# A change to a kernel

A Trainium2 kernel in raw Bass. Each change is traced through the code before it is run; then its result is given, and at the end why.

## The inputs

From the reference program:

~~~python
kernel_name = 'mk_pixart_seq_d2_seqx_r4_1ea5ff'
~~~

The reference program's inputs, by name, type and shape:

~~~text
x: float32 [4, 512, 256]
cond_1024: float32 [4, 256]
ctx_768: float32 [4, 64, 192]
L0_xcond_n1_w: float32 [256, 512]
L0_xcond_n1_b: float32 [512]
L0_xcond_n2_w: float32 [256, 512]
L0_xcond_n2_b: float32 [512]
L0_xcond_n3_w: float32 [256, 512]
L0_xcond_n3_b: float32 [512]
L0_xcond_q1: float32 [256, 1024]
L0_xcond_k1: float32 [256, 1024]
L0_xcond_v1: float32 [256, 1024]
L0_xcond_o1_w: float32 [1024, 256]
L0_xcond_o1_b: float32 [256]
L0_xcond_q2: float32 [256, 1024]
L0_xcond_k2: float32 [192, 1024]
L0_xcond_v2: float32 [192, 1024]
L0_xcond_o2_w: float32 [1024, 256]
L0_xcond_o2_b: float32 [256]
L0_xcond_ff_w1: float32 [256, 2048]
L0_xcond_ff_b1: float32 [2048]
L0_xcond_ff_w2: float32 [1024, 256]
L0_xcond_ff_b2: float32 [256]
L1_xcond_ln1_w: float32 [256]
L1_xcond_ln1_b: float32 [256]
L1_xcond_g1_w: float32 [256, 256]
L1_xcond_g1_b: float32 [256]
L1_xcond_b1_w: float32 [256, 256]
L1_xcond_b1_b: float32 [256]
L1_xcond_ln2_w: float32 [256]
L1_xcond_ln2_b: float32 [256]
L1_xcond_g2_w: float32 [256, 256]
L1_xcond_g2_b: float32 [256]
L1_xcond_b2_w: float32 [256, 256]
L1_xcond_b2_b: float32 [256]
L1_xcond_sa_wq: float32 [256, 1024]
L1_xcond_sa_wkv: float32 [256, 2048]
L1_xcond_sa_wo: float32 [1024, 256]
L1_xcond_sa_bo: float32 [256]
L1_xcond_ca_lnc_w: float32 [192]
L1_xcond_ca_lnc_b: float32 [192]
L1_xcond_ca_wq: float32 [256, 1024]
L1_xcond_ca_wkv: float32 [192, 2048]
L1_xcond_ca_wo: float32 [1024, 256]
L1_xcond_ca_bo: float32 [256]
L1_xcond_ff_w1: float32 [256, 1024]
L1_xcond_ff_b1: float32 [1024]
L1_xcond_ff_w2: float32 [1024, 256]
L1_xcond_ff_b2: float32 [256]
~~~

## The kernel

This version passes the check below. Parts that the changes do not touch are left out, as marked.

~~~python
import concourse.bass as bass
import numpy as np
from concourse import mybir
from contextlib import ExitStack
F32 = mybir.dt.float32
F32R = mybir.dt.float32r
ALU = mybir.AluOpType
ACT = mybir.ActivationFunctionType
AX = mybir.AxisListType
B, N, D = 4, 512, 256
H, DH = 16, 64
J, DC = 64, 192
P = 128
TT = N // P
KT = D // P
HP = H // 2
CP = DC // 2
JT = N // P
TILES = 2 * TT
FT = 4 * D // P
LNS = 5
EPS = 1e-5
SCALE = DH ** -0.5
SUBLAYERS = ["self0", "cross0", "ff0", "self1", "cross1", "ff1"]
LN_OF = [0, 1, 2, 3, 3, 4]
PAIR = 2
JOBS = [(k, which) for k in range(6) for which in range(PAIR)]
SCORE_BANKS = [0, 1, 2, 3]
OUT_BANKS = [1, 2, 3, 2]
OUT_READ = {0: 0, 1: 1, 2: 4, 3: 3}
TRANSPOSE_BANKS = [4, 5]
O_BANK = 6
PROJ_BANK = 7
def build(nc, a, out):
    ctx = ExitStack()
    nc.disable_value_cache = True
    def sb(name, shape, dtype=F32):
        return ctx.enter_context(nc.sbuf_tensor(name, shape, dtype))
    def split(name, shape):
        return [sb(f"{name}_{part}", shape, F32R) for part in ("high", "low")]
    def sem(name):
        return ctx.enter_context(nc.semaphore(name))
# ... lines 43 to 87 left out
    q_stack = [sb(f"q_stack{i}", [P, 2, N], F32R) for i in range(2)]
    k_stack = [sb(f"k_stack{i}", [P, 2, N], F32R) for i in range(2)]
    k_high = [sb(f"k_high{i}", [P, N], F32R) for i in range(2)]
    v_s = [sb(f"v_s{i}", [P, JT, P]) for i in range(2)]
    o_whole = [t[:, :, :].rearrange("p j d -> p (j d)") for t in v_s]
# ... lines 93 to 96 left out
    bank = [ctx.enter_context(nc.psum_tensor(f"bank{i}", [P, 512], F32)) for i in range(8)]
# ... lines 98 to 110 left out
    def nth(k, which, b):
        return b * 6 + (2 * k - 5 * which)
    class Signals:
        pass
    sig = []
    for k, name in enumerate(SUBLAYERS):
# ... lines 117 to 126 left out
        else:
# ... lines 128 to 146 left out
            if k in (0, 3):
                s.k_proj = sem(f"{name}_k_proj")
                s.q_high = sem(f"{name}_q_high")
                s.k_high = sem(f"{name}_k_high")
                s.k_crossed = sem(f"{name}_k_crossed")
            else:
                s.shifted = sem(f"{name}_shifted")
# ... lines 154 to 162 left out
    OWN, OTHER = [slice(0, DH), slice(DH, P)], [slice(DH, P), slice(0, DH)]
    SWAP = [i ^ 1 for i in range(32)]
    block = ctx.enter_context(nc.Block())
    CONSTS = [(ident, "ident"), (cond_t, "cond_t"), (ada_w, "ada_w"), (ada_vec, "ada_vec"),
# ... lines 167 to 169 left out
    def full(t):
        return t[tuple(slice(None) for _ in t.shape)]
    @block.sync
    def _(sp):
        def load_pair(k, slot, s):
            if k in (0, 3):
                sp.dma_start(w_qkv[slot][:, :, :, :], a[f"w_qkv{k // 3}"][s, :, :, :, :])\
                    .then_inc(sig[k].w[slot], 16)
            else:
                sp.dma_start(w_xq[slot][:, :, :], a[f"w_xq{k // 3}"][s, :, :, :])\
                    .then_inc(sig[k].w[slot], 16)
        def load_kv(k, slot, s):
            sp.dma_start(w_xkv[slot][:, :, :, :], a[f"w_xkv{k // 3}"][s, :, :, :, :])\
                .then_inc(sig[k].w_kv[slot], 16)
        def load_x(which, b):
            sp.dma_start(xs[which][:, :, :], a["x"][b, :, :].rearrange("(t p) d -> p t d", p=P))\
                .then_inc(x_arrived[which], 16)
# ... lines 187 to 196 left out
        def load_w_out(k):
            sp.dma_start(w_out[:, :, :], a[f"w_out{k}"]).then_inc(w_out_in, 16)
        load_w_out(0)
        sp.dma_start(w_ff[2][:, :, :], a["w_ff0"]).then_inc(w_ff_in, 16)
        for first_b in range(0, B, PAIR):
            for k, which in JOBS:
                b = first_b + which
                if k in (0, 1, 3, 4):
# ... lines 205 to 213 left out
                    nxt = k if which == 0 else (k + 3) % 6
                    if not (k >= 3 and b == B - 1):
                        for u in range(2):
                            sp.wait_ge(used, (b * HP + HP - 1 + u) * each)
                            load_pair(nxt, u, u)
                            if cross:
                                sp.wait_ge(sig[k].v_proj, b * HP + HP - 1 + u)
                                load_kv(nxt, u, u)
                if which == 0 and not (k == 5 and b + PAIR > B - 1):
                    sp.wait_ge(w_out_split, (first_b // PAIR * 6 + k + 1) * 8)
                    load_w_out((k + 1) % 6)
                if (k, which) == (3, 0):
                    sp.wait_ge(sig[2].up, (first_b + PAIR) * FT)
                    sp.dma_start(w_ff[5], a["w_ff1"]).then_inc(w_ff_in, 16)
                if (k, which) == (0, 0) and first_b:
                    sp.wait_ge(sig[5].up, first_b * FT)
                    sp.dma_start(w_ff[2][:, :, :], a["w_ff0"]).then_inc(w_ff_in, 16)
# ... lines 231 to 239 left out
    def _(pool):
# ... lines 241 to 254 left out
        def norm_std(k, which, b):
            pool.wait_ge(row_stats, nth(k, which, b) * 8 + 8)
            pool.tensor_tensor(rstd[:, :, :], mv[:, :, 1:2], eps[:, :, :], ALU.add)\
                .then_inc(row_rstd, 1)
            pool.wait_ge(row_rstd, nth(k, which, b) * 2 + 1)
            pool.tensor_tensor(rstd[:, :, :], rstd[:, :, :], half[:, :, :], ALU.pow)\
                .then_inc(row_rstd, 1)
        def add_bias(k, which, b):
            x = xs[which]
            pool.wait_ge(normed, nth(k, which, b) * TT + TT)
            for t in range(TT):
                pool.tensor_tensor(x[:, t, :], x[:, t, :], out_bias[:, k, :], ALU.add)\
                    .then_inc(biased, 1)
        def round_to(high, raw):
            nothing = zero[:, 0:1]
            if len(raw.shape) == 3:
                nothing = nothing.unsqueeze(2)
            return pool.tensor_tensor(high, raw, nothing.to_broadcast(list(raw.shape)), ALU.add)
        def split_pair(k, g, par, second, fresh=False):
# ... lines 274 to 287 left out
        def split_w_out(k, pp, c):
            pool.wait_ge(w_out_in, pp * 96 + (k + 1) * 16)
            if k:
                pool.wait_ge(out_proj_done, nth(k, 0, pp * PAIR) * TT)
            tiles = slice(c * 2, c * 2 + 2) if isinstance(c, int) else bass.ds(c * 2, 2)
            raw, *part = (t[:, tiles, :] for t in (w_out, *w_out_parts))
            round_to(part[0], raw).then_inc(w_out_split, 1)
            pool.wait_ge(w_out_split, pp * 48 + c * 2 + (8 * k + 1))
            pool.tensor_tensor(part[1], raw, part[0], ALU.subtract).then_inc(w_out_split, 1)
        def rotate(k, par, n, g):
            s = sig[k]
            pool.wait_ge(s.q_rot if n == 0 else s.k_rot, g * 2 + 2)
            at = 2 * (n if k == 3 else par)
            pool.tensor_tensor(rot[:, at + 1, :], rot[:, at + 1, :], rope_sin[:, :], ALU.mult)\
                .then_inc(s.pool, 1)
            pool.wait_ge(s.pool, g * 2 + (1 + n) if k == 3 else g + 1)
            dst = rot[:, 2 * n, :] if k == 3 else q_t[par][:, :]
            done = s.q if k == 4 else s.q_sum if n == 0 else s.k_sum
            pool.tensor_tensor(dst, rot[:, at, :], rot[:, at + 1, :], ALU.add).then_inc(done, 1)
        def rotate_pair(k, g, par):
            if k in (3, 4):
                rotate(k, par, 0, g)
            if k == 3:
                rotate(k, par, 1, g)
        def low_of_inner(s, m, g, tmp):
            pool.tensor_tensor(inner_parts[1][:, m, :], tmp, inner_parts[0][:, m, :], ALU.subtract)\
                .then_inc(s.inner, 1)
        def o_low(k, sx, g, par):
            pool.wait_ge(sig[k].o_high, g * 2 + 2)
            low_of_inner(sig[k], sx, g, o_whole[par])
        def first_splits(nxt, which_pair):
            if nxt and nxt[0] % 3 != 2:
                k, which, b = nxt
                if not which_pair:
                    split_pair(k, b * HP, 0, False, which == 0)
                else:
                    split_pair(k, b * HP + 1, 1, True, which == 0)
        def self_attention(job, nxt, pp):
            k, which, b = job
            g = b * HP
            rotate_pair(k, g + 1, 1)
            split_pair(k, g + 2, 0, False)
            if nxt:
                norm_std(*nxt)
            rotate_pair(k, g + 2, 0)
            split_pair(k, g + 3, 1, True)
            with pool.Fori(0, 2) as i:
                for u in range(2):
                    rotate_pair(k, b * HP + i * 2 + (u + 3), 1 - u)
                    split_pair(k, b * HP + i * 2 + (u + 4), u, u == 1)
                    if which == 0:
                        split_w_out(k, pp, i * 2 + u)
            rotate_pair(k, g + 7, 1)
            first_splits(nxt, 0)
            first_splits(nxt, 1)
            if nxt:
                add_bias(*nxt)
# ... lines 345 to 368 left out
        def feed_forward(job, nxt, pp):
            k, which, b = job
            if nxt:
                norm_std(*nxt)
            if which == 0:
                for c in range(4):
                    split_w_out(k, pp, c)
            first_splits(nxt, 0)
            first_splits(nxt, 1)
            if nxt:
                add_bias(*nxt)
# ... lines 380 to 393 left out
    def over_pairs(eng, b, body, end):
        body(0, b * HP, 0, True, False)
        with eng.Fori(0, 3) as i:
            body(i * 2 + 1, b * HP + i * 2 + 1, 1, False, False)
            body(i * 2 + 2, b * HP + i * 2 + 2, 0, False, False)
        body(HP - 1, b * HP + (HP - 1), 1, False, True)
        end(b * HP + HP)
    def over_cross_pairs(eng, b, body, end):
        body(0, b * HP, 0, True, False, True)
        with eng.Fori(0, 2) as i:
            for u in range(2):
                body(i * 2 + (u + 1), b * HP + i * 2 + (u + 1), 1 - u, False, False, True)
        body(5, b * HP + 5, 1, False, False, True)
        body(6, b * HP + 6, 0, False, False, False)
        body(7, b * HP + 7, 1, False, True, False)
        end(b * HP + HP)
    def over_jobs(eng, begin, start, run, finish):
        with eng.Fori(0, B // PAIR) as pp:
            jobs = [(k, which, pp * PAIR + which) for k, which in JOBS]
            begin(*jobs[0])
            start(*jobs[0])
            for n, job in enumerate(jobs):
                nxt = jobs[n + 1] if n + 1 < len(jobs) else None
                run(job, nxt, jobs[n - 1] if n else None)
                if nxt:
                    start(*nxt)
                finish(*job)
    @block.tensor
    def _(pe):
        mm = pe.matmul
        PRODUCTS = ((0, 0), (0, 1), (1, 0))
        def mm_parts(to, terms):
            n = len(terms) * len(PRODUCTS)
            for i, (lhs, rhs) in enumerate(terms):
                for j, (x, y) in enumerate(PRODUCTS):
                    at = i * len(PRODUCTS) + j
                    ins = mm(to, lhs[x], rhs[y], start=(at == 0), stop=(at == n - 1))
            return ins
# ... lines 432 to 444 left out
        def norm_turn(k, which, b, c):
            for t in range(TT):
                if c == 0:
                    pe.wait_ge(normed, nth(k, which, b) * TT + (t + 1))
                ins = pe.transpose(bank[TRANSPOSE_BANKS[c]][:, t * P:t * P + P],
                                   xn[:, t, c * P:c * P + P], ident[:, :])
            ins.then_inc(turned, 1)
        def h_ready(k, b):
            if k % 3 == 2:
                pe.wait_ge(sig[k].h0, b + 1)
                pe.wait_ge(sig[k].h1, b + 1)
            else:
                pe.wait_ge(sig[k].h1, b * 4 + 4)
        def out_free(prev, banks):
            if prev:
                tiles = max(OUT_READ[i] for i in banks)
                if tiles:
                    pe.wait_ge(x_updated, nth(*prev) * TT + tiles)
        def out_proj(k, which, b):
            s = sig[k]
            pe.wait_ge(w_out_split, (b - which) * 24 + (8 * k + 8))
            pe.wait_ge(s.inner, b * HP + (HP if k % 3 != 1 else HP + 2))
            for t in range(TT):
                if t == 3:
                    pe.wait_ge(x_updated, nth(k, which, b) * TT + 2)
                tokens = slice(t * P, t * P + P)
                mm_parts(bank[OUT_BANKS[t]][:, 0:D],
                         [([x[:, kt, tokens] for x in inner_parts], [w[:, kt, :] for w in w_out_parts])
                          for kt in range(HP)]).then_inc(out_proj_done, 1)
        def project(s, par, n, h, to, done):
            mm_parts(bank[to][:, :], [([w[:, n, kt, :] for w in w_qk_parts[par]],
                                       [x[:, kt, :] for x in h]) for kt in range(KT)])\
                .then_inc(done, 1)
        def project_v(s, par, to=PROJ_BANK):
            for t in range(JT):
                for kt in range(KT):
                    ins = mm(bank[to][:, t * P:t * P + P], h_t[:, kt, t * P:t * P + P],
                             w_qkv[par][:, 2, kt, :], start=(kt == 0), stop=(kt == KT - 1))
            ins.then_inc(s.v_proj, 1)
        def self_start(k, which, b):
            s, h = sig[k], h_parts
            h_ready(k, b)
            pe.wait_ge(s.w_split, b * (2 * HP) + 2)
            project(s, 0, 0, h, PROJ_BANK, s.q_proj)
            project(s, 0, 1, h, TRANSPOSE_BANKS[0], s.k_proj)
            project_v(s, 0, TRANSPOSE_BANKS[1])
        def self_attention(job, nxt, prev):
            k, which, b = job
            s, h = sig[k], h_parts
            def read(done, rotated, g):
                if k == 3:
                    pe.wait_ge(rotated, g * 2 + 2)
                else:
                    pe.wait_ge(done, g + 1)
            def score(t, g, par, first):
                h, it = divmod(t, TT)
                if not (first and t < 4):
                    pe.wait_ge(s.exp, g * TILES + (t - 3))
                else:
                    out_free(prev, [SCORE_BANKS[t]])
                to, q = bank[SCORE_BANKS[t % 4]][:, :], q_stack[par][:, h, it * P:it * P + P]
                mm(to, q_stack[par][OWN[h], h, it * P:it * P + P], k_high[par][OWN[h], :],
                   start=True, stop=False)
                mm(to, q, k_stack[par][:, h, :], start=False, stop=True).then_inc(s.scores, 1)
            def turn(t, g, first):
                pe.wait_ge(s.probs, g * TILES + (t + 1))
                if not (first and t < 2):
                    pe.wait_ge(s.probs_t, g * TILES + (t - 1))
                elif t == 1:
                    pe.wait_ge(s.v, g + 1)
                for jt in range(JT):
                    ins = pe.transpose(bank[TRANSPOSE_BANKS[t % 2]][:, jt * P:jt * P + P],
                                       probs[:, t % 4, jt * P:jt * P + P], ident[:, :])
                ins.then_inc(s.probs_turned, 1)
            def weigh(g, par):
                pe.wait_ge(s.probs_t, g * TILES)
                pe.wait_ge(s.v, g)
                for jt in range(JT):
                    for h in range(2):
                        ins = mm(bank[O_BANK][DH * h:DH * h + DH, :],
                                 v_s[par][:, jt, DH * h:DH * h + DH], probs_t[:, h, jt, :],
                                 start=(jt == 0), stop=(jt == JT - 1))
                ins.then_inc(s.o, 1)
            def body(sx, g, par, first, last):
                pe.wait_ge(s.q, g + 1)
                pe.wait_ge(s.k, g + 1)
                pe.wait_ge(s.k_crossed, g + 1)
                for t in range(4):
                    score(t, g, par, first)
                if not last:
                    pe.wait_ge(s.w_split, g * 2 + 4)
                    pe.wait_ge(s.v, g + 1)
                    project(s, 1 - par, 0, h, PROJ_BANK, s.q_proj)
                if not first:
                    weigh(g, 1 - par)
                for t in range(TILES):
                    turn(t, g, first)
                    if t == 1 and not last:
                        if not first:
                            pe.wait_ge(s.inner, g)
                        project(s, 1 - par, 1, h, O_BANK, s.k_proj)
                    if t + 4 < TILES:
                        score(t + 4, g, par, first)
                    if last:
                        continue
                    if t == 4:
                        read(s.q, s.q_rot if k == 3 else None, g + 1)
                        project_v(s, 1 - par)
            def end(g):
                if nxt:
                    for c in range(KT):
                        pe.wait_ge(s.probs_t, g * TILES - 1 + c)
                        norm_turn(*nxt, c)
                weigh(g, 1)
            over_pairs(pe, b, body, end)
        def front_q(k, which, g, par, to=PROJ_BANK, first=False):
            s, h = sig[k], h_parts
            pe.wait_ge(s.w_split, g * 2 + 2)
            if not first:
                pe.wait_ge(s.q_rot if k == 4 else s.q, g * 2 if k == 4 else g)
            mm_parts(bank[to][:, :], [([w[:, kt, :] for w in w_xq_parts[par]],
                                       [x[:, kt, :] for x in h]) for kt in range(KT)])\
                .then_inc(s.q_proj, 1)
        def front_kv(k, which, g, par, second, first=False):
            s, c = sig[k], k // 3
            pe.wait_ge(s.w_kv[par], g * 8 + (8 if second else 16))
            if not first:
                pe.wait_ge(s.v, g)
                pe.wait_ge(s.k, g)
            for kt in range(2):
                mm(bank[0][:, 0:J], w_xkv[par][:, 0, kt, :], ctx_b[which][:, c, kt, :],
                   start=(kt == 0), stop=(kt == 1))
            for h in range(2):
                for kt in range(2):
                    ins = mm(bank[0][J * h:J * h + J, J + DH * h:J + DH * h + DH],
                             ctx_b[which][:, c, kt, :], w_xkv[par][:, 1, kt, DH * h:DH * h + DH],
                             start=(kt == 0), stop=(kt == 1))
            ins.then_inc(s.v_proj, 1)
        def cross_start(k, which, b):
            h_ready(k, b)
            front_q(k, which, b * HP, 0, first=True)
            front_kv(k, which, b * HP, 0, False, first=True)
            front_q(k, which, b * HP + 1, 1, TRANSPOSE_BANKS[0], first=True)
        def cross_attention(job, nxt, prev):
            k, which, b = job
            s = sig[k]
            def score(g, par):
                pe.wait_ge(s.q, g + 1)
                pe.wait_ge(s.k, g + 1)
                for it in range(TT):
                    ins = mm(bank[1 + par][:, it * P:it * P + P], q_t[par][:, it * P:it * P + P],
                             k_diag[par][:, :], start=True, stop=True)
                ins.then_inc(s.scores, 1)
            def turn(g, par):
                pe.wait_ge(s.probs, g + 1)
                for it in range(TT):
                    ins = pe.transpose(bank[TRANSPOSE_BANKS[par]][:, it * P:it * P + P],
                                       probs[:, 2 * par, it * P:it * P + P], ident[:, :])
                ins.then_inc(s.probs_turned, 1)
            def weigh(g, par):
                pe.wait_ge(s.probs_t, g + 1)
                pe.wait_ge(s.v, g + 1)
                mm(bank[O_BANK][:, :], v_diag[par][:, :], probs_t[:, par, 0, :],
                   start=True, stop=True).then_inc(s.o, 1)
            def body(sx, g, par, first, last, ahead):
                if first:
                    out_free(prev, [1])
                score(g, par)
                if not first:
                    turn(g - 1, 1 - par)
                if first:
                    out_free(prev, [2])
                if not last:
                    front_kv(k, which, g + 1, 1 - par, not par)
                if ahead:
                    front_q(k, which, g + 2, par)
                if not first:
                    weigh(g - 1, 1 - par)
            def end(g):
                turn(g - 1, 1)
                if nxt:
                    norm_turn(*nxt, 0)
                    pe.wait_ge(s.probs_t, g)
                    norm_turn(*nxt, 1)
                weigh(g - 1, 1)
            over_cross_pairs(pe, b, body, end)
        def feed_forward(job, nxt, prev):
            k, which, b = job
            s = sig[k]
            free = s.gated if k == 2 else s.gelu
            pe.wait_ge(w_ff_in, (b - which) * 16 + (16 if k == 2 else 32))
            for m in range(FT):
                banks = [m % 2, 3 - m % 2]
                if m < 2:
                    out_free(prev, banks if k == 2 or m == 1 else banks[:1])
                else:
                    pe.wait_ge(free, b * FT + (m - 1))
                halves = (m, FT + m) if k == 2 else (m,)
                for to, col in zip(banks, halves):
                    for kt in range(KT):
                        ins = mm(bank[to][:, :], w_ff[k][:, kt, col * P:col * P + P],
                                 h_t[:, kt, :], start=(kt == 0), stop=(kt == KT - 1))
                ins.then_inc(s.up, 1)
            if nxt:
                for c in range(KT):
                    norm_turn(*nxt, c)
        def begin(k, which, b):
            for c in range(KT):
                norm_turn(k, which, b, c)
        setup()
        over_jobs(pe, begin,
                  lambda k, which, b: (self_start, cross_start, lambda *_: h_ready(k, b))[k % 3]
                  (k, which, b),
                  lambda job, nxt, prev: (self_attention, cross_attention, feed_forward)[job[0] % 3]
                  (job, nxt, prev), out_proj)
    @block.scalar
    def _(act):
        def h_out(k, which, b):
            s = sig[k]
            act.wait_ge(turned, nth(k, which, b) * KT + 1)
            act.activation(h_t[:, 0, :], bank[TRANSPOSE_BANKS[0]][:, :], ACT.Identity,
                           bias=coef_b[which][:, LN_OF[k], 1, 0:1],
                           scale=coef_b[which][:, LN_OF[k], 0, 0:1]).then_inc(s.h0, 1)
            if k % 3 != 2:
                act.wait_ge(s.h0, b * 2 + 1)
                act.activation(h_parts[0][:, 0, :], h_t[:, 0, :], ACT.Copy).then_inc(s.h0, 1)
        def q_high(k, g, par, n, src):
            s = sig[k]
            if k == 3:
                act.wait_ge(s.q_sum if n == 0 else s.k_sum, g + 1)
                src = rot[:, 2 * n, :]
            else:
                act.wait_ge(s.q_proj if n == 0 else s.k_proj, g + 1)
                src = bank[src][:, :]
            if n == 0:
                for h in range(2):
                    ins = act.activation(q_stack[par][OWN[h], h, :], src[OWN[h], :], ACT.Copy,
                                         scale=SCALE)
                ins.then_inc(s.q_high, 1)
            else:
                act.activation(k_high[par][:, :], src, ACT.Copy).then_inc(s.k_high, 1)
                if k == 3:
                    for h in range(2):
                        ins = act.activation(k_stack[par][OTHER[h], h, :], src[OWN[h], :], ACT.Copy)
                    ins.then_inc(s.k_crossed, 1)
        def v_out(k, g, par, src=PROJ_BANK):
            act.wait_ge(sig[k].v_proj, g + 1)
            act.activation(v_s[par][:, :, :], bank[src][:, :], ACT.Copy).then_inc(sig[k].v, 1)
        def self_start(k, which, b):
            q_high(k, b * HP, 0, 0, PROJ_BANK)
            q_high(k, b * HP, 0, 1, TRANSPOSE_BANKS[0])
            v_out(k, b * HP, 0, TRANSPOSE_BANKS[1])
        def self_attention(job, nxt):
            k, which, b = job
            s = sig[k]
            def exp(t, g):
                act.wait_ge(s.neg_max, g * TILES + (t + 1))
                act.activation(probs[:, t % 4, :], bank[SCORE_BANKS[t % 4]][:, :], ACT.Exp,
                               bias=neg_max[:, t:t + 1], scale=1.0, accum_out=sums[:, t:t + 1])\
                    .then_inc(s.exp, 1)
            def turned_out(t, g):
                h, it = divmod(t, TT)
                act.wait_ge(s.probs_turned, g * TILES + (t + 1))
                act.activation(probs_t[:, h, :, it * P:it * P + P],
                               bank[TRANSPOSE_BANKS[t % 2]][:, :].rearrange("p (j i) -> p j i", j=JT),
                               ACT.Copy).then_inc(s.probs_t, 1)
            def o_high(sx, g):
                act.wait_ge(s.o, g)
                act.activation(inner_parts[0][:, sx, :], bank[O_BANK][:, :], ACT.Copy)\
                    .then_inc(s.o_high, 1)
            def body(sx, g, par, first, last):
                for t in range(4):
                    exp(t, g)
                if k == 0 and not last:
                    q_high(k, g + 1, 1 - par, 0, PROJ_BANK)
                if not first:
                    o_high(sx - 1, g)
                for t in range(TILES):
                    turned_out(t, g)
                    if t == 0:
                        exp(4, g)
                    if not last:
                        if k == 3 and t == 1:
                            q_high(k, g + 1, 1 - par, 0, PROJ_BANK)
                        if t == (1 if k == 0 else 4):
                            q_high(k, g + 1, 1 - par, 1, O_BANK)
                        if t == 6:
                            v_out(k, g + 1, 1 - par)
                    if 2 <= t <= 4:
                        exp(t + 3, g)
            def end(g):
                if nxt:
                    h_out(*nxt)
                o_high(HP - 1, g)
            over_pairs(act, b, body, end)
        def q_out(k, g, par, src=PROJ_BANK):
            if k == 1:
                act.wait_ge(sig[k].q_proj, g + 1)
                act.activation(q_t[par][:, :], bank[src][:, :], ACT.Copy).then_inc(sig[k].q, 1)
        def ctx_v_out(k, g, par):
            act.wait_ge(sig[k].v_proj, g + 1)
            act.wait_ge(sig[k].k, g + 1)
            for h in range(2):
                r = slice(J * h, J * h + J)
                ins = act.activation(v_diag[par][r, DH * h:DH * h + DH],
                                     bank[0][r, J + DH * h:J + DH * h + DH], ACT.Copy)
            ins.then_inc(sig[k].v, 1)
        def cross_start(k, which, b):
            q_out(k, b * HP, 0)
            ctx_v_out(k, b * HP, 0)
            q_out(k, b * HP + 1, 1, TRANSPOSE_BANKS[0])
        def cross_attention(job, nxt):
            k, which, b = job
            s = sig[k]
            def turned_out(g, par):
                act.wait_ge(s.probs_turned, g + 1)
                act.activation(probs_t[:, par, 0, :], bank[TRANSPOSE_BANKS[par]][:, :], ACT.Copy)\
                    .then_inc(s.probs_t, 1)
            def o_out(sx, g, par):
                act.wait_ge(s.inner, g)
                act.wait_ge(s.o, g)
                act.activation(o_whole[par], bank[O_BANK][:, :], ACT.Copy).then_inc(s.o_high, 1)
            def o_high(sx, g, par):
                act.wait_ge(s.o_high, g * 2 - 1)
                act.activation(inner_parts[0][:, sx, :], o_whole[par], ACT.Copy)\
                    .then_inc(s.o_high, 1)
            def body(sx, g, par, first, last, ahead):
                if not first:
                    turned_out(g - 1, 1 - par)
                act.wait_ge(s.shifted, g + 1)
                act.activation(probs[:, 2 * par, :], probs[:, 2 * par + 1, :], ACT.Exp, scale=SCALE)\
                    .then_inc(s.exp, 1)
                if ahead:
                    q_out(k, g + 2, par)
                if not first:
                    o_out(sx - 1, g, 1 - par)
                if not last:
                    ctx_v_out(k, g + 1, 1 - par)
                if not first:
                    o_high(sx - 1, g, 1 - par)
            def end(g):
                turned_out(g - 1, 1)
                if nxt:
                    h_out(*nxt)
                o_out(HP - 1, g, 1)
                o_high(HP - 1, g, 1)
            over_cross_pairs(act, b, body, end)
        def feed_forward(job, nxt):
            k, which, b = job
            s = sig[k]
            for m in range(FT):
                act.wait_ge(s.up, b * FT + (m + 1))
                if k == 2:
                    if m >= 2:
                        act.wait_ge(s.gated, b * FT + (m - 1))
                    src, bias = bank[3 - m % 2], ff_bias[:, FT + m:FT + m + 1]
                else:
                    if m >= 2:
                        act.wait_ge(s.inner, b * FT + (m - 1))
                    src, bias = bank[m % 2], ff_bias[:, 2 * FT + m:2 * FT + m + 1]
                dst = hidden[:, m % 2, :]
                act.activation(dst, src[:, :], ACT.Gelu, bias=bias, scale=1.0).then_inc(s.gelu, 1)
            if nxt:
                h_out(*nxt)
        def begin(k, which, b):
            act.wait_ge(batch_ready, b * 2 + 4)
            h_out(k, which, b)
        over_jobs(act, begin,
                  lambda k, which, b: (self_start, cross_start, lambda *_: None)[k % 3](k, which, b),
                  lambda job, nxt, prev: (self_attention, cross_attention, feed_forward)[job[0] % 3]
                  (job, nxt), lambda *_: None)
    @block.vector
    def _(dve):
        def setup():
            dve.wait_ge(consts_in, 16 * (len(CONSTS) + 1))
            for b in range(B):
                dve.bn_stats(ctx_stats[:, b, :], ctx_rows[:, b, :]).then_inc(setup_dve, 1)
            dve.wait_ge(setup_dve, B)
            for b in range(B):
                dve.bn_aggr(ctx_mv[:, b, :], ctx_stats[:, b, :]).then_inc(setup_dve, 1)
            dve.wait_ge(setup_dve, 2 * B)
            dve.wait_ge(setup_pool, 9)
            for b in range(B):
                dve.tensor_scalar(ctx_norm[:, b, :], ctx_rows[:, b, :], ctx_mv[:, b, 0:1],
                                  ctx_rstd[:, b, :], ALU.subtract, ALU.mult).then_inc(setup_dve, 1)
            dve.wait_ge(setup_pe, 1)
            emb = bank[0][:, 0:10 * KT * B].rearrange("p (m b) -> p m b", b=B)
            for n in range(3):
                for c in range(KT):
                    v = 4 * n + c
                    dve.tensor_scalar(coef[:, :, n, 0, c], emb[:, v, :], ada_vec[:, v:v + 1], 1.0,
                                      ALU.add, ALU.add)
                    ins = dve.tensor_scalar(coef[:, :, n, 1, c], emb[:, v + 2, :],
                                            ada_vec[:, v + 2:v + 3], None, ALU.add)
            for n in range(2):
                for c in range(KT):
                    m = 12 + 4 * n + c
                    dve.tensor_scalar(ada_tmp[:, 2 * n, c, :], emb[:, m, :], vec(n, c, 0), 1.0,
                                      ALU.add, ALU.add).then_inc(setup_dve, 1)
                    dve.tensor_scalar(ada_tmp[:, 2 * n + 1, c, :], emb[:, m + 2, :], vec(n, c, 1),
                                      None, ALU.add).then_inc(setup_dve, 1)
            dve.wait_ge(setup_dve, 3 * B + 8)
            for n in range(2):
                for c in range(KT):
                    dve.tensor_scalar(coef[:, :, 3 + n, 0, c], ada_tmp[:, 2 * n, c, :], vec(n, c, 2),
                                      None, ALU.mult).then_inc(setup_dve, 1)
                    dve.scalar_tensor_tensor(out=coef[:, :, 3 + n, 1, c],
                                             in0=ada_tmp[:, 2 * n, c, :], scalar=vec(n, c, 3),
                                             in1=ada_tmp[:, 2 * n + 1, c, :], op0=ALU.mult,
                                             op1=ALU.add).then_inc(setup_dve, 1)
            dve.wait_ge(setup_pe, 2)
            turned = bank[1][0:CP, :].rearrange("p (b c j) -> p b c j", b=B, c=2)
            for c in range(2):
                dve.tensor_scalar(ctx_all[:, 1, :, c, :], turned[:, :, c, :], ctx_vec[:, 0, c:c + 1],
                                  ctx_vec[:, 1, c:c + 1], ALU.mult, ALU.add).then_inc(setup_dve, 1)
            dve.wait_ge(setup_dve, 3 * B + 18)
        def vec(n, c, i):
            at = 12 + (n * 4 + i) * KT + c
            return ada_vec[:, at:at + 1]
        def norm_stats(k, which, b):
            s, x = sig[k], xs[which]
            if k == 0:
                dve.wait_ge(x_arrived[which], (b + (2 - which)) * 8)
            else:
                dve.wait_ge(x_updated, nth(k - 1, which, b) * TT + TT)
            for t in range(TT):
                dve.bn_stats(stats[:, t, :], x[:, t, :]).then_inc(row_stats, 1)
            dve.wait_ge(row_stats, nth(k, which, b) * 8 + 4)
            dve.tensor_tensor(totals[:, :, :], stats[:, :, 1:3], stats[:, :, 4:6], ALU.add)\
                .then_inc(row_stats, 1)
            dve.tensor_tensor(apart[:, :, :], stats[:, :, 1:2], stats[:, :, 4:5], ALU.subtract)\
                .then_inc(row_stats, 1)
            dve.wait_ge(row_stats, nth(k, which, b) * 8 + 6)
            dve.tensor_scalar(mv[:, :, 0:1], totals[:, :, 0:1], 0.5, None, ALU.mult)
            dve.scalar_tensor_tensor(out=apart[:, :, :], in0=apart[:, :, :], scalar=0.25,
                                     in1=apart[:, :, :], op0=ALU.mult, op1=ALU.mult)\
                .then_inc(row_stats, 1)
            dve.wait_ge(row_stats, nth(k, which, b) * 8 + 7)
            dve.scalar_tensor_tensor(out=mv[:, :, 1:2], in0=totals[:, :, 1:2], scalar=1.0 / D,
                                     in1=apart[:, :, :], op0=ALU.mult, op1=ALU.add)\
                .then_inc(row_stats, 1)
        def norm_apply(k, which, b):
            s, x = sig[k], xs[which]
            dve.wait_ge(row_rstd, nth(k, which, b) * 2 + 2)
            for t in range(TT):
                dve.tensor_scalar(xn[:, t, :], x[:, t, :], mv[:, t, 0:1], rstd[:, t, :],
                                  ALU.subtract, ALU.mult).then_inc(normed, 1)
        def h_out(k, which, b):
            s = sig[k]
            dve.wait_ge(turned, nth(k, which, b) * KT + 2)
            dve.tensor_scalar(h_t[:, 1, :], bank[TRANSPOSE_BANKS[1]][:, :],
                              coef_b[which][:, LN_OF[k], 0, 1:2],
                              coef_b[which][:, LN_OF[k], 1, 1:2], ALU.mult, ALU.add)\
                .then_inc(s.h1, 1)
            if k % 3 != 2:
                high, low = h_parts
                dve.wait_ge(s.h1, b * 4 + 1)
                dve.tensor_copy(high[:, 1, :], h_t[:, 1, :]).then_inc(s.h1, 1)
                dve.wait_ge(s.h1, b * 4 + 2)
                dve.tensor_tensor(low[:, 1, :], h_t[:, 1, :], high[:, 1, :], ALU.subtract)\
                    .then_inc(s.h1, 1)
                dve.wait_ge(s.h0, b * 2 + 2)
                dve.tensor_tensor(low[:, 0, :], h_t[:, 0, :], high[:, 0, :], ALU.subtract)\
                    .then_inc(s.h1, 1)
        def residual(k, which, b):
            s, x = sig[k], xs[which]
            dve.wait_ge(biased, nth(k, which, b) * TT + TT)
            for t in range(TT):
                dve.wait_ge(out_proj_done, nth(k, which, b) * TT + (t + 1))
                dve.tensor_tensor(x[:, t, :], bank[OUT_BANKS[t]][:, 0:D], x[:, t, :], ALU.add)\
                    .then_inc(x_updated, 1)
        def rope(k, n, g, src=PROJ_BANK):
            s = sig[k]
            parts = s.q_rot if n == 0 else s.k_rot
            dve.wait_ge(s.q_proj if n == 0 else s.k_proj, g + 1)
            dve.tensor_tensor(rot[:, 2 * n, :], bank[src][:, :], rope_cos[:, :], ALU.mult)\
                .then_inc(parts, 1)
            dve.stream_shuffle(rot[:, 2 * n + 1, :], bank[src][:, :], SWAP).then_inc(parts, 1)
        def q_low(k, g, par, n, src=PROJ_BANK):
            s = sig[k]
            dve.wait_ge(s.q_high if n == 0 else s.k_high, g + 1)
            whole = rot[:, 2 * n, :] if k == 3 else bank[src][:, :]
            for h in range(2):
                own, other = OWN[h], OTHER[h]
                if n == 0:
                    ins = dve.scalar_tensor_tensor(
                        out=q_stack[par][other, h, :], in0=whole[own, :], scalar=SCALE,
                        in1=q_stack[par][own, h, :], op0=ALU.mult, op1=ALU.subtract)
                else:
                    ins = dve.tensor_tensor(k_stack[par][own, h, :], whole[own, :],
                                            k_high[par][own, :], ALU.subtract)
            ins.then_inc(s.q if n == 0 else s.k, 1)
            if k == 0 and n == 1:
                for h in range(2):
                    ins = dve.tensor_copy(k_stack[par][OTHER[h], h, :], k_high[par][OWN[h], :])
                ins.then_inc(s.k_crossed, 1)
        def self_start(k, which, b):
            for n, src in ((0, PROJ_BANK), (1, TRANSPOSE_BANKS[0])):
                if k == 3:
                    rope(k, n, b * HP, src)
                else:
                    q_low(k, b * HP, 0, n, src)
            if k == 3:
                q_low(k, b * HP, 0, 0)
                q_low(k, b * HP, 0, 1)
        def self_attention(job, nxt):
            k, which, b = job
            s = sig[k]
            def row_max(t, g):
                dve.wait_ge(s.scores, g * TILES + (t + 1))
                dve.tensor_reduce(neg_max[:, t:t + 1], bank[SCORE_BANKS[t % 4]][:, :], AX.X,
                                  ALU.max, negate=True).then_inc(s.neg_max, 1)
            def normalise(t, g):
                dve.wait_ge(s.exp, g * TILES + (t + 1))
                dve.reciprocal(recips[:, t:t + 1], sums[:, t:t + 1]).then_inc(s.recip, 1)
                dve.wait_ge(s.recip, g * TILES + (t + 1))
                dve.tensor_scalar(probs[:, t % 4, :], probs[:, t % 4, :], recips[:, t:t + 1], None,
                                  ALU.mult).then_inc(s.probs, 1)
            def o_out(sx, g):
                dve.wait_ge(s.o_high, g)
                dve.tensor_tensor(inner_parts[1][:, sx, :], bank[O_BANK][:, :],
                                  inner_parts[0][:, sx, :], ALU.subtract).then_inc(s.inner, 1)
            def body(sx, g, par, first, last):
                for t in range(3):
                    row_max(t, g)
                normalise(0, g)
                row_max(3, g)
                normalise(1, g)
                if k == 3 and not last:
                    rope(k, 0, g + 1)
                normalise(2, g)
                normalise(3, g)
                if k == 0 and not last:
                    q_low(k, g + 1, 1 - par, 0)
                if last and nxt:
                    norm_apply(*nxt)
                if not first:
                    o_out(sx - 1, g)
                row_max(4, g)
                if first and nxt:
                    norm_stats(*nxt)
                if k == 3 and not last:
                    rope(k, 1, g + 1, O_BANK)
                row_max(5, g)
                normalise(4, g)
                if k == 0 and not last:
                    q_low(k, g + 1, 1 - par, 1, O_BANK)
                row_max(6, g)
                normalise(5, g)
                row_max(7, g)
                if k == 3 and not last:
                    q_low(k, g + 1, 1 - par, 0)
                normalise(6, g)
                normalise(7, g)
                if k == 3 and not last:
                    q_low(k, g + 1, 1 - par, 1)
            def end(g):
                if nxt:
                    h_out(*nxt)
                o_out(HP - 1, g)
            over_pairs(dve, b, body, end)
        def cross_q_out(k, g, par, src=PROJ_BANK):
            if k == 4:
                s = sig[k]
                dve.wait_ge(s.q_proj, g + 1)
                dve.tensor_tensor(rot[:, 2 * par, :], bank[src][:, :], rope_cos[:, :],
                                  ALU.mult).then_inc(s.q_rot, 1)
                dve.stream_shuffle(rot[:, 2 * par + 1, :], bank[src][:, :], SWAP)\
                    .then_inc(s.q_rot, 1)
        def ctx_k_out(k, g, par):
            s = sig[k]
            dve.wait_ge(s.v_proj, g + 1)
            src = bank[0][:, 0:J]
            if k == 4:
                dve.tensor_tensor(rot_k[:, 0, :], src, rope_cos[:, 0:J], ALU.mult)\
                    .then_inc(s.k_rot, 1)
                dve.stream_shuffle(rot_k[:, 1, :], src, SWAP).then_inc(s.k_rot, 1)
                dve.wait_ge(s.k_rot, g * 3 + 2)
                dve.tensor_tensor(rot_k[:, 1, :], rot_k[:, 1, :], rope_sin[:, 0:J], ALU.mult)\
                    .then_inc(s.k_rot, 1)
                dve.wait_ge(s.k_rot, g * 3 + 3)
            for h in range(2):
                r = slice(DH * h, DH * h + DH)
                c = slice(J * h, J * h + J)
                if k == 4:
                    ins = dve.tensor_tensor(k_diag[par][r, c], rot_k[r, 0, :], rot_k[r, 1, :],
                                            ALU.add)
                else:
                    ins = dve.tensor_copy(k_diag[par][r, c], bank[0][r, 0:J])
            ins.then_inc(s.k, 1)
        def cross_start(k, which, b):
            cross_q_out(k, b * HP, 0)
            ctx_k_out(k, b * HP, 0)
            cross_q_out(k, b * HP + 1, 1, TRANSPOSE_BANKS[0])
        def cross_attention(job, nxt):
            k, which, b = job
            s = sig[k]
            rows = 2 * TT
            def by_row(ap):
                return ap.rearrange("p (r j) -> p r j", j=J)
            def across(ap):
                return ap.unsqueeze(2).to_broadcast([P, rows, J])
            def softmax_a(g, par):
                dve.wait_ge(s.scores, g + 1)
                dve.tensor_reduce(neg_max[:, :], by_row(bank[1 + par][:, :]), AX.X, ALU.max,
                                  negate=True).then_inc(s.neg_max, 1)
                dve.wait_ge(s.neg_max, g + 1)
                dve.tensor_tensor(by_row(probs[:, 2 * par + 1, :]), by_row(bank[1 + par][:, :]),
                                  across(neg_max[:, :]), ALU.add).then_inc(s.shifted, 1)
            def softmax_b(g, par):
                dve.wait_ge(s.exp, g + 1)
                dve.tensor_reduce(sums[:, :], by_row(probs[:, 2 * par, :]), AX.X, ALU.add)\
                    .then_inc(s.sums, 1)
                dve.wait_ge(s.sums, g + 1)
                dve.reciprocal(recips[:, :], sums[:, :]).then_inc(s.recip, 1)
                dve.wait_ge(s.recip, g + 1)
                dve.tensor_tensor(by_row(probs[:, 2 * par, :]), by_row(probs[:, 2 * par, :]),
                                  across(recips[:, :]), ALU.mult).then_inc(s.probs, 1)
            def body(sx, g, par, first, last, ahead):
                softmax_a(g, par)
                if last and nxt:
                    norm_apply(*nxt)
                if not last:
                    ctx_k_out(k, g + 1, 1 - par)
                softmax_b(g, par)
                if ahead:
                    cross_q_out(k, g + 2, par)
                if first and nxt:
                    norm_stats(*nxt)
            over_cross_pairs(dve, b, body, lambda g: h_out(*nxt) if nxt else None)
        def feed_forward(job, nxt):
            k, which, b = job
            s = sig[k]
            if nxt:
                norm_stats(*nxt)
            for m in range(FT):
                tmp = hidden[:, m % 2, :]
                dve.wait_ge(s.gelu, b * FT + (m + 1))
                if k == 2:
                    tmp = hidden_gated[:, m % 2, :]
                    dve.scalar_tensor_tensor(out=tmp, in0=bank[m % 2][:, :],
                                             scalar=ff_bias[:, m:m + 1], in1=hidden[:, m % 2, :],
                                             op0=ALU.add, op1=ALU.mult).then_inc(s.gated, 1)
                    dve.wait_ge(s.gated, b * FT + (m + 1))
                high, low = (t[:, m, :] for t in inner_parts)
                dve.tensor_copy(high, tmp).then_inc(s.high, 1)
                dve.wait_ge(s.high, b * FT + (m + 1))
                dve.tensor_tensor(low, tmp, high, ALU.subtract).then_inc(s.inner, 1)
                if m == 3 and nxt:
                    norm_apply(*nxt)
            if nxt:
                h_out(*nxt)
        setup()
        def begin(k, which, b):
            for i in range(PAIR):
                dve.tensor_copy(coef_b[i][:, :, :, :], coef[:, b + i, :, :, :])\
                    .then_inc(batch_ready, 1)
                dve.tensor_copy(ctx_b[i][:, :, :, :], ctx_all[:, :, b + i, :, :])\
                    .then_inc(batch_ready, 1)
            dve.wait_ge(batch_ready, b * 2 + 4)
            norm_stats(k, which, b)
            norm_apply(k, which, b)
            h_out(k, which, b)
        over_jobs(dve, begin,
                  lambda k, which, b: (self_start, cross_start, lambda *_: None)[k % 3](k, which, b),
                  lambda job, nxt, prev: (self_attention, cross_attention, feed_forward)[job[0] % 3]
                  (job, nxt), residual)
    ctx.close()
def kernel(**inputs):
    import concourse.bacc as bacc
    from concourse.bass_utils import run_bass_kernel_spmd
    g = {n: np.asarray(v) for n, v in inputs.items()}
    l0 = {n[9:]: v for n, v in g.items() if n.startswith("L0_xcond_")}
    l1 = {n[9:]: v for n, v in g.items() if n.startswith("L1_xcond_")}
    def by_partition(w, p=P):
        return w.reshape(-1, p, w.shape[1]).transpose(1, 0, 2)
    def columns(v, p=P):
        return v.reshape(-1, p).T
    def per_pair(w, p=P):
        t = w.shape[0] // p
        return w.reshape(t, p, HP, P).transpose(2, 1, 0, 3)
    inner = H * DH
    arrays = {
        "x": g["x"],
        "cond_t": by_partition(g["cond_1024"].T),
        "ctx_rows": g["ctx_768"].transpose(1, 0, 2),
        "ctx_t": g["ctx_768"].reshape(B, J, 2, CP).transpose(3, 0, 2, 1),
        "ident": np.eye(P, dtype=np.float32),
        "ada_w": by_partition(np.concatenate(
            [l0["n1_w"], l0["n2_w"], l0["n3_w"], l1["g1_w"], l1["b1_w"], l1["g2_w"], l1["b2_w"]], 1)),
        "ada_vec": np.concatenate([columns(v) for v in (
            l0["n1_b"], l0["n2_b"], l0["n3_b"], l1["g1_b"], l1["b1_b"], l1["ln1_w"], l1["ln1_b"],
            l1["g2_b"], l1["b2_b"], l1["ln2_w"], l1["ln2_b"])], 1),
        "ctx_vec": np.stack([columns(l1["ca_lnc_w"], CP), columns(l1["ca_lnc_b"], CP)], 1),
        "out_bias": np.broadcast_to(np.stack(
            [l0["o1_b"], l0["o2_b"], l0["ff_b2"], l1["sa_bo"], l1["ca_bo"], l1["ff_b2"]]), (P, 6, D)),
        "ff_bias": np.concatenate([columns(l0["ff_b1"]), columns(l1["ff_b1"])], 1),
        "w_ff0": by_partition(l0["ff_w1"]),
        "w_ff1": by_partition(l1["ff_w1"]),
    }
    for k, w in enumerate((l0["o1_w"], l0["o2_w"], l0["ff_w2"], l1["sa_wo"], l1["ca_wo"],
                           l1["ff_w2"])):
        arrays[f"w_out{k}"] = by_partition(w)
    qkv = [(l0["q1"], l0["k1"], l0["v1"]),
           (l1["sa_wq"], l1["sa_wkv"][:, :inner], l1["sa_wkv"][:, inner:])]
    cross = [(l0["q2"], l0["k2"], l0["v2"]),
# ... lines 1151 to 1158 left out
    cos, sin = (np.tile(np.repeat(f(angle), 2, 1).T, (2, 1)) for f in (np.cos, np.sin))
    sign = np.tile(np.array([-1.0, 1.0], np.float32), P // 2)[:, None]
# ... lines 1161 to 1163 left out
    aps = {n: nc.dram_tensor(n + "_dram", v.shape, F32, kind="ExternalInput").ap()
           for n, v in arrays.items()}
    out = nc.dram_tensor("out_dram", (B, N, D), F32, kind="ExternalOutput").ap()
# ... lines 1167 to 1170 left out
~~~

## The check

Each version is built for the chip and then run in the instruction-level simulator with its race detector on. The run must end, and the outputs must be finite and agree with the reference within bounds. A version can fail by a data race, a semaphore race, a deadlock, NaN or inf, wrong values, a read of memory that it has not written, or a refusal by the build. The simulator fills memory that was never written with NaN and refuses most reads of bytes that still belong to an earlier tile.

## Change 1, to the kernel above

~~~diff
--- before.py
+++ after.py
@@ -683,10 +683,9 @@
                 ins.then_inc(s.q_high, 1)
             else:
                 act.activation(k_high[par][:, :], src, ACT.Copy).then_inc(s.k_high, 1)
-                if k == 3:
-                    for h in range(2):
-                        ins = act.activation(k_stack[par][OTHER[h], h, :], src[OWN[h], :], ACT.Copy)
-                    ins.then_inc(s.k_crossed, 1)
+                for h in range(2):
+                    ins = act.activation(k_stack[par][OTHER[h], h, :], src[OWN[h], :], ACT.Copy)
+                ins.then_inc(s.k_crossed, 1)
         def v_out(k, g, par, src=PROJ_BANK):
             act.wait_ge(sig[k].v_proj, g + 1)
             act.activation(v_s[par][:, :, :], bank[src][:, :], ACT.Copy).then_inc(sig[k].v, 1)
@@ -726,7 +725,7 @@
                     if not last:
                         if k == 3 and t == 1:
                             q_high(k, g + 1, 1 - par, 0, PROJ_BANK)
-                        if t == (1 if k == 0 else 4):
+                        if t == 4:
                             q_high(k, g + 1, 1 - par, 1, O_BANK)
                         if t == 6:
                             v_out(k, g + 1, 1 - par)
@@ -934,10 +933,6 @@
                     ins = dve.tensor_tensor(k_stack[par][own, h, :], whole[own, :],
                                             k_high[par][own, :], ALU.subtract)
             ins.then_inc(s.q if n == 0 else s.k, 1)
-            if k == 0 and n == 1:
-                for h in range(2):
-                    ins = dve.tensor_copy(k_stack[par][OTHER[h], h, :], k_high[par][OWN[h], :])
-                ins.then_inc(s.k_crossed, 1)
         def self_start(k, which, b):
             for n, src in ((0, PROJ_BANK), (1, TRANSPOSE_BANKS[0])):
                 if k == 3:
@@ -987,11 +982,11 @@
                     rope(k, 1, g + 1, O_BANK)
                 row_max(5, g)
                 normalise(4, g)
-                if k == 0 and not last:
-                    q_low(k, g + 1, 1 - par, 1, O_BANK)
                 row_max(6, g)
                 normalise(5, g)
                 row_max(7, g)
+                if k == 0 and not last:
+                    q_low(k, g + 1, 1 - par, 1, O_BANK)
                 if k == 3 and not last:
                     q_low(k, g + 1, 1 - par, 0)
                 normalise(6, g)
~~~

### Trace

1. Hunks in order.
- Hunk 1: ScalarE `q_high` with n=1 now also copies `src[OWN[h], :]` into `k_stack[par][OTHER[h], h, :]` for k=0 and increments `s.k_crossed`. For k=0, `src` is PSUM `bank[src]`: bank 4 in `self_start`, bank 6 (`O_BANK`) in the body.
- Hunk 2: for k=0, ScalarE `q_high(k, g + 1, 1 - par, 1, O_BANK)` moves from t=1 to t=4.
- Hunk 3: the VectorE copies from `k_high` into `k_stack` and their `k_crossed` increment are removed. No wait goes with them.
- Hunk 4: VectorE `q_low(k, g + 1, 1 - par, 1, O_BANK)` for k=0 moves from after `normalise(4, g)` to after `row_max(7, g)`.

2. Does the `k_crossed` count hold? One increment per pair before, one per pair now: `self_start` gives g+1 for g=b*8, and each non-last body gives the next. For b=0 the value is 1 after the start, 2 after body 0 and 8 after body 6. `pe.wait_ge(s.k_crossed, g + 1)` asks 1 to 8. ScalarE is the sole incrementer, and the counts match.

3. Who touches the bank after `k_high` is signalled? ScalarE for k=0, n=1 issues:
- `act.activation(k_high[par][:, :], src, ACT.Copy).then_inc(s.k_high, 1)`
- then two more activations that read `src[OWN[0], :]` (partitions 0-63) and `src[OWN[1], :]` (partitions 64-127) of the same bank.

VectorE `q_low` has one wait, `dve.wait_ge(s.q_high if n == 0 else s.k_high, g + 1)`. It then reads `whole[own, :]` with `whole = bank[src][:, :]`, h=0 on partitions 0-63 and h=1 on 64-127.

4. First trip, k=0, b=0, g=0, `self_start`, src = `TRANSPOSE_BANKS[0]` = bank 4. `k_high` reaches 1 when the first activation completes. ScalarE goes on to read bank 4, quadrants 0-1, then quadrants 2-3. VectorE, released by `k_high >= 1`, reads bank 4, quadrants 0-1, then 2-3.

Is there a line that orders the two? VectorE no longer touches `k_crossed`. Its earlier wait, `q_high >= 1`, is signalled before all three K activations. ScalarE's two copies wait on nothing. So the reads are unordered, on the same bank and the same quadrants.

5. Do two reads conflict? The Trainium skill, page "PSUM — Partial Sum Buffer", states that two different engines on one bank and quadrant at once raise a collision, a ScalarE read with a VectorE read included, and that colliding readers mostly get wrong data. For k=3 both engines take `rot[:, 2 * n, :]`, which is SBUF, so the block had no PSUM operand there. Extending it to k=0 creates the conflict, in the first job.

6. In the body, bank 6, g=0. ScalarE at t=4 runs `turned_out(4)`, the three K activations, then `exp(7)`. VectorE `q_low` follows `row_max(7, 0)`, whose last wait is `scores >= 8`. TensorE `score(7)` needs `exp >= 4` and is issued after `turn(3)`, which needs `probs_t >= 2`. `normalise(5)` needs `exp >= 6`, issued at t=2. All of these precede t=4 on ScalarE. The first wait that covers the copies is `exp >= 8` in `normalise(7)`, after `q_low`. The same unordered pair therefore recurs on bank 6 for g=0, for g=3, and up to g=6. Body 7 has `last` set and skips it.

7. Can the moved waits deadlock? ScalarE at t=4 waits `k_proj >= g+2`, issued by TensorE at t=1. VectorE `q_low` waits `k_high >= g+2`. ScalarE reaches it after `turned_out(4)`, which needs `turn(4)`, which needs `probs >= 8g+5` from `normalise(4)`, earlier on VectorE. TensorE at t=4 waits `s.q >= g+2`, given by the n=0 `q_low` after `normalise(3)`. No cycle forms.

8. Is the next TensorE write to a source bank ordered? Bank 6 is next written by `weigh` in body g+1, and bank 4 by `turn(0)`. Both come after `pe.wait_ge(s.k, g + 1)` and `pe.wait_ge(s.k_crossed, g + 1)` at the top of that body, which cover both readers.

9. Is `k_stack[1 - par]` still being read when ScalarE overwrites it? Its last readers are the scores of pair g-1. ScalarE has waited on `k_proj >= g+2`, a later matmul, and the Trainium skill, page "TensorE: Matmul & The Clock Gate", states that matmuls complete in program order. That closes it. The ScalarE writes (`OTHER[h]`) and VectorE writes (`OWN[h]`) lie on disjoint partitions.

10. Operands and values. ScalarE may read PSUM and write SBUF. The new copy converts the same fp32 source to F32R as the `k_high` copy does, so it is expected to hold the high part. Whether the builder accepts a PSUM input starting at partition 0 with an output at 64 on ScalarE is not decided by the printed lines, and the Trainium skill does not say. The allocations and the pool's `split_pair` are left out and are not guessed at.

11. Weighing. Counts, deadlock and write-after-read checks close. The unordered ScalarE and VectorE reads of bank 4 in the first `self_start` have no ordering line on any schedule, and they repeat on bank 6. The forecast is a PSUM bank conflict reported as a data race, met ahead of any wrong values.

Verdict before the run: it fails with a data race (chance of passing: 12 in 100).

### Result

The version failed with a data race.

~~~text
PsumBankConflict: PSUM bank conflict (core 0): DVE READ(bank4) and the earlier Activation READ(bank4) both use PSUM bank 4, partitions 0-31, and nothing orders them: the earlier instruction is Activation instruction #6 and engine DVE is only synchronized with Activation instructions through #5.
Prior Instruction I-19013 : ACT Activation out=[dt.float32r@k_stack0_set+65536:[[1024, 64], [1, 512]]] in=[dt.float32@bank4_set:[[512, 64], [1, 512]], 0, 1, 0] func=ActivationFunctionType.Copy 
Current Instruction I-26492 : DVE TensorTensor wait:S[self0_k_high]>=R[DVE_tmp_26489] out=[dt.float32r@k_stack0_set:[[1024, 64], [1, 512]]] in=[dt.float32@bank4_set:[[512, 64], [1, 512]], dt.float32r@k_high0_set:[[512, 64], [1, 512]]] op=AluOpType.subtract 
~~~

## Trying a fix

Step 4 found this: Activation #6 is the first `k_stack0` copy out of bank 4, while VectorE's `self0_k_high` wait reaches only #5. VectorE needs a `k_crossed` wait in `q_low`; placed there, it also covers the bank 6 reads of step 6.

~~~diff
--- before.py
+++ after.py
@@ -923,4 +923,6 @@
             s = sig[k]
             dve.wait_ge(s.q_high if n == 0 else s.k_high, g + 1)
+            if k == 0 and n == 1:
+                dve.wait_ge(s.k_crossed, g + 1)
             whole = rot[:, 2 * n, :] if k == 3 else bank[src][:, :]
             for h in range(2):
~~~

`k_crossed` rises with the second copy, the last ScalarE read of the source bank, once per pair, so `g + 1` fits. No cycle appears: in the body the copies need `normalise(4, g)`, `row_max(6, g)` (through `exp(6, g)`, ahead of them on ScalarE) and the projection at t=1, all ahead of `q_low`, and ScalarE needs nothing later from VectorE. The remaining risk is a fault hidden behind the first conflict, such as an ordering in the moved body calls; the traced orders speak against it. Chance of passing: 90 in 100.

The patched version passed the check.

The run confirms that waiting for both copies clears the conflict and that build, counts and values hold with the moved calls; the patched version was not run on a chip. The patch cures the fault and keeps the change. VectorE's K low part can no longer overlap the two copies, and its h=0 half waits for the second copy too, though that one reads only the other 64 partitions. The `k_high` wait stays, though `k_crossed` now implies it. No other printed place needs mending.

## Why change 1 failed

The rule is in the message and in the Trainium skill, "PSUM — Partial Sum Buffer": two engines on one bank and quadrant need ordering, reads against reads included. Before the change, ScalarE's last read of the K bank for k=0 was the one that increments `k_high`, and VectorE made the crossed copies from `k_high[par]` in SBUF.

A chip is exposed too: where the reads overlap, that page gives status 1004 and wrong data (not run).

The trace in hindsight. Step 4 decided it, and step 5 supplied the rule.

The results settle the doubt in step 10: the build accepted a PSUM input from partition 0 with the output on `OTHER[0]`, and the patched version's outputs agreed with the reference.

The repeat on bank 6 in step 6 was never shown by a run, as the check of the failing version stopped at bank 4. In the patched version the added wait in `q_low` covers the body calls as well, and that version ran to the end.

To carry over. When an instruction is extended to a case where its source becomes a PSUM bank, check whether it is issued after the increment that releases another engine onto that bank. Two engines reading the same bank and quadrant need ordering just as a write does.
